# A change to a kernel

A Trainium2 kernel in raw Bass. Each change is traced through the code before it is run; then its result is given, and at the end why.

## The inputs

The reference program's inputs, by name, type and shape:

~~~text
L0_attn_query: float32 [1, 1024, 256]
L0_attn_kv_k: float32 [32, 128, 256]
L0_attn_kv_v: float32 [32, 128, 256]
L0_attn_Wq: float32 [256, 256]
L0_attn_Wo: float32 [256, 256]
L0_ffn_router_w: float32 [8, 256]
L0_ffn_w1: float32 [8, 256, 64]
L0_ffn_w2: float32 [8, 64, 256]
L0_ffn_w3: float32 [8, 256, 64]
L0_c: float32 [1, 256]
L0_wmod: float32 [256, 1536]
L1_attn_key: float32 [2, 256, 256]
L1_attn_value: float32 [2, 256, 256]
L1_attn_Wqkv: float32 [768, 256]
L1_attn_Wproj: float32 [256, 256]
L1_attn_bproj: float32 [256]
L1_ffn_ln1_w: float32 [256]
L1_ffn_ln2_w: float32 [256]
L1_ffn_wq: float32 [256, 2048]
L1_ffn_wk: float32 [256, 2048]
L1_ffn_wv: float32 [256, 2048]
L1_ffn_wo: float32 [2048, 256]
L1_ffn_gate_w: float32 [16, 256]
L1_ffn_eg_w: float32 [16, 176, 256]
L1_ffn_eu_w: float32 [16, 176, 256]
L1_ffn_ed_w: float32 [16, 256, 176]
L1_ffn_sg_w: float32 [352, 256]
L1_ffn_su_w: float32 [352, 256]
L1_ffn_sd_w: float32 [256, 352]
L1_c: float32 [1, 256]
L1_wmod: float32 [256, 1536]
~~~

## The kernel

This version passes the check below. Parts that the changes do not touch are left out, as marked.

~~~python
from contextlib import ExitStack
import numpy as np
import concourse.bass as bass
from concourse import mybir
F32 = mybir.dt.float32
BF16 = mybir.dt.bfloat16
F32R = mybir.dt.float32r
ALU = mybir.AluOpType
ACT = mybir.ActivationFunctionType
AX = mybir.AxisListType
P = 128
T = 1024
TT = T // P
D = 256
DC = D // P
H = 16
HD = 16
QH = 512
STRIP = 64
# ... lines 20 to 25 stand in the diff
        ctx.callback(self.end)
    def end(self):
        for s in self.cleared:
            self.nc.release_semaphore(s)
        numbers = [s.num for s in self.sems]
        self.nc.clear_and_free_semaphores(self.sems)
        self.cleared[:] = [self.nc.alloc_semaphore(name=f"{self.tag}_held{n}", num=n) for n in numbers]
    def sb(self, name, shape, dt=F32):
        return self.ctx.enter_context(self.nc.sbuf_tensor(f"{self.tag}_{name}", shape, dt))
    def sem(self, name):
        self.sems.append(self.nc.alloc_semaphore(name=f"{self.tag}_{name}"))
        return self.sems[-1]
    def block(self):
        return self.ctx.enter_context(self.nc.Block())
CLEARED = []
def head_groups(first, last):
    return [(c, max(first, 8 * c), min(last, 8 * c + 8)) for c in range(DC) if max(first, 8 * c) < min(last, 8 * c + 8)]
def load_sums(eng, o4, o_dram, first, last, loaded):
    for c, lo, hi in head_groups(first, last):
# ... lines 45 to 52 stand in the diff
        self.shift = 6
        self.turn_at = nkt - 6
        self.nch = nkt * P // 1024
        self.ring = 3
        self.group = 4
        self.pring = 2 * self.group
        self.groups = nkt // self.group
        self.us = 2 * H
        self.chunks = self.us * self.steps
        self.early = 2
        self.room = room = Room(nc, ctx, tag, CLEARED)
        sb, sem = room.sb, room.sem
        self.k_in = sb("k_in", [P, self.per_strip], F32)
        self.k_rows = sb("k_rows", [P, nb, self.per_strip], F32R)
        self.q_rows = sb("q_rows", [P, nb, T], F32R)
        self.v_in = sb("v_in", [P, nkt * HD], F32)
        self.v_ext = sb("v_ext", [P, nb, nkt, 32], F32)
        self.probs = sb("probs", [P, self.pring, QH], F32)
        self.o_out = sb("o_out", [P, 2, QH], F32)
        self.max_part = sb("max_part", [P, 2, 4, self.nch], F32)
# ... lines 73 to 80 stand in the diff
        self.k_split = sem("k_split")
        self.q_loaded = [sem(f"q_loaded{b}") for b in range(nb)]
        self.v_loaded = sem("v_loaded")
        self.v_ready = sem("v_ready")
        self.zeros_ready = sem("zeros_ready")
        self.v_const = sem("v_const")
        self.s1_full = sem("s1_full")
        self.s1_free = sem("s1_free")
        self.neg_ready = sem("neg_ready")
        self.max_steps = sem("max_steps")
# ... lines 91 to 97 stand in the diff
        self.o_full = sem("o_full")
        self.o_stored = [sem(f"o_stored{b}") for b in range(2)]
        self.o4_loaded = sem("o4_loaded")
    def filling(self, j):
        return j + (j >= self.turn_at)
    def bank_of(self, n):
        return 4 + n % self.ring
    def strip_of(self, j, rows):
        return slice(STRIP * (j % 2), STRIP * (j % 2) + rows)
    def load_k(self, sp, h):
        keys = self.k_dram[HD * h:HD * h + HD, :]
        for n in range(2):
            part = keys[:, n * self.per_strip:(n + 1) * self.per_strip]
            at = STRIP * n
            sp.dma_start(self.k_in[at:at + 2 * HD, :],
                         part.unsqueeze(0).broadcast_to([2, HD, self.per_strip])).then_inc(self.k_loaded, 16)
            sp.dma_start(self.k_in[at + LOW_K:at + MROW, :], part).then_inc(self.k_loaded, 16)
    def load_v(self, sp, h):
        sp.dma_start(self.v_in[:, :], self.v_dram[h, :, :]).then_inc(self.v_loaded, 16)
    def split_keys(self, pool, h):
        b = h % self.nb
        pool.wait_ge(self.k_loaded, 64 * (h + 1))
        pool.tensor_tensor(self.k_rows[:, b, :], self.k_in[:, :], self.zeros[:, 0:1].broadcast_to([P, self.per_strip]),
                           ALU.add).then_inc(self.k_high, 1)
        pool.wait_ge(self.k_high, h + 1)
        for s in range(2):
            low = slice(STRIP * s + LOW_K, STRIP * s + MROW)
            pool.tensor_tensor(self.k_rows[low, b, :], self.k_in[low, :], self.k_rows[low, b, :],
                               ALU.subtract).then_inc(self.k_split, 1)
        pool.wait_ge(self.k_split, 2 * h + 2)
    def copy_v(self, pool, h):
        b = h % self.nb
        pool.wait_ge(self.v_loaded, 16 * (h + 1))
        if h >= self.nb:
            pool.wait_ge(self.o_full, 2 * (h - self.nb + 1))
        v = self.v_in[:, :].rearrange("p (k d) -> p k d", d=HD)
        z = self.zeros[:, :].rearrange("p (k d) -> p k d", d=HD)
        pool.tensor_tensor(self.v_ext[:, b, :, 0:HD], v, z, ALU.add).then_inc(self.v_ready, 1)
    def prefetch(self, block):
        @block.gpsimd
        def _(pool):
# ... lines 139 to 144 stand in the diff
        def _(sp):
            sp.wait_ge(self.k_set, 1)
            self.load_k(sp, 0)
            self.load_v(sp, 0)
    def run(self, block, load_q, q_loads, o4):
        psum, nkt, nb, steps, groups, group, us = self.psum, self.nkt, self.nb, self.steps, self.groups, self.group, self.us
        q_rows, k_rows = self.q_rows, self.k_rows
        ahead = steps + self.shift
        def heads_split(u):
# ... lines 154 to 165 stand in the diff
            for h in range(1, self.early + 1):
                sp.wait_ge(self.k_split, 2 * h)
                self.load_k(sp, h)
# ... lines 169 to 179 stand in the diff
                    load_q(sp, q_rows[:, h % nb, :], h + nb, self.q_loaded[h % nb])
                while sent < min(H, heads_split(u) + 1):
                    sp.wait_ge(self.k_split, 2 * sent)
                    self.load_k(sp, sent)
                    sp.wait_ge(self.v_ready, sent)
                    self.load_v(sp, sent)
                    sent += 1
                if u == us - 3:
                    for n in range(2):
                        sp.wait_ge(self.o_stored[n], 16 * (H - 1))
                    load_sums(sp, o4, self.o_dram, 0, H - 1, self.o4_loaded)
            for n in range(2):
                sp.wait_ge(self.o_stored[n], 16 * H)
            sp.wait_ge(self.o4_loaded, 16 * 4 * len(head_groups(0, H - 1)))
        @block.gpsimd
        def _(pool):
            def split_max(u):
                n = u % 2
# ... lines 198 to 213 stand in the diff
                self.copy_v(pool, h)
            done = self.early
            split_max(0)
            for u in range(us):
                if u + 1 < us:
                    split_max(u + 1)
                for h in range(done, heads_split(u)):
                    self.copy_v(pool, h)
                    self.split_keys(pool, h)
                done = heads_split(u)
        @block.tensor
        def _(pe):
            def first_wait(n):
                u, c = n // steps, n % steps
                if n >= 2:
                    pe.wait_ge(self.s1_free, n - 1)
                if c == 0 and u % 2 == 0:
                    h = u // 2
                    pe.wait_ge(self.q_loaded[h % nb], 16 * q_loads * (h // nb + 1))
                    pe.wait_ge(self.k_split, 2 * h + 2)
            def first_half(n, s):
                u, c = n // steps, n % steps
                b, half, qt, ch = (u // 2) % nb, u % 2, c // self.nch, c % self.nch
                q0, k0 = half * QH + qt * P, ch * 512
                rows = self.strip_of(s, MROW)
                return pe.matmul(psum[:, 2 * (n % 2) + s, :], q_rows[rows, b, q0:q0 + P], k_rows[rows, b, k0:k0 + 512],
                                 start=True, stop=True)
            def bank_free(u, n):
                if n < self.ring:
                    u, n = u - 1, n + nkt + 1
                if u < 0:
                    return
                if n - self.ring == self.turn_at:
                    if u + 1 < us:
                        pe.wait_ge(self.row_ready, u + 2)
                else:
# ... lines 250 to 260 stand in the diff
                pe.wait_ge(self.exp_done, u * nkt + group * (n + 1))
                if n == 0:
                    if u > 0:
                        pe.wait_ge(self.o_full, u)
                    pe.wait_ge(self.v_ready, u // 2 + 1)
                for j in range(group * n, group * (n + 1)):
                    g, block_at = j % 4, (j % 2) * (nkt // 2) + j // 2
                    mm = pe.matmul(psum[32 * g:32 * g + 32, 7, :], self.v_ext[:, b, block_at, :], self.probs[:, j % self.pring, :],
                                   start=(j < 4), stop=(j >= nkt - 4))
                mm.then_inc(self.pv_done, 1)
# ... lines 271 to 282 stand in the diff
                two = one + 1
                second_wait(u, j)
                second_wait(u, j + 1)
                second_chunk(u, j)
                second_chunk(u, j + 1)
                if one < self.chunks:
                    first_wait(one)
                    first_half(one, 0)
                    first_half(one, 1).then_inc(self.s1_full, 1)
                if j + 2 == self.turn_at and u + 1 < us:
                    turn_maxima(u + 1)
                second_wait(u, j + 2)
                second_chunk(u, j + 2)
                if two < self.chunks:
                    first_wait(two)
                    first_half(two, 1)
                    first_half(two, 0).then_inc(self.s1_full, 1)
                second_wait(u, j + 3)
                second_chunk(u, j + 3)
# ... lines 302 to 310 left out
            for u in range(us):
                for g in range(groups):
                    slot(u, g)
            pv_group(us - 1, groups - 1)
        @block.vector
        def _(dve):
            def first_pass_chunk(n):
                u, c = n // steps, n % steps
                dve.wait_ge(self.s1_full, n + 1)
                dve.tensor_reduce(self.max_part[:, u % 2, c // self.nch, c % self.nch:c % self.nch + 1],
                                  psum[:, 2 * (n % 2):2 * (n % 2) + 2, :], AX.XY, ALU.max).then_inc(self.s1_free, 1)
                if c == steps - 1:
                    dve.wait_ge(self.s1_free, n + 1)
                    if u >= 2:
                        dve.wait_ge(self.max_ready, u - 1)
                    dve.tensor_reduce(self.neg_max[:, u % 2, :], self.max_part[:, u % 2, :, :], AX.X, ALU.max,
                                      negate=True).then_inc(self.neg_ready, 1)
            def take_sums(u):
                half = u % 2
                dve.wait_ge(self.pv_done, (u + 1) * groups)
                if u >= 2:
                    dve.wait_ge(self.o_stored[half], 16 * (u // 2))
                dve.tensor_copy(self.o_out[:, half, :], psum[:, 7, :]).then_inc(self.o_full, 1)
# ... lines 334 to 339 stand in the diff
                for s in range(steps):
                    if s == 2 and u > 0:
                        take_sums(u - 1)
                    n = u * steps + s + ahead
                    if n < self.chunks:
                        first_pass_chunk(n)
            take_sums(us - 1)
        @block.scalar
# ... lines 348 to 356 stand in the diff
                for j in range(nkt):
                    p = u * nkt + j
                    if j == self.turn_at and u + 1 < us:
                        put_row(u + 1)
                    act.wait_ge(self.s2_full, p + 1)
                    if p >= self.pring and p % group == 0:
                        act.wait_ge(self.pv_done, (p - self.pring) // group + 1)
                    act.activation(self.probs[:, p % self.pring, :], psum[:, self.bank_of(self.filling(j)), :],
                                   ACT.Exp).then_inc(self.exp_done, 1)
LN_EPS = 1e-5
RMS_EPS = 1e-6
def setup(nc, psum, c_dram, wmod_dram, ident_dram, ident, ident_bf, mod_col, mod_row, gates, x_dram, x, extra_dram, extra, attention):
    with ExitStack() as ctx:
        r = Room(nc, ctx, "setup", CLEARED)
        c_sb = r.sb("c", [P, 2 * DC])
        wmod = r.sb("wmod", [P, 2, DC, 6 * D])
        c_loaded, x_loaded, id_loaded = r.sem("c_loaded"), r.sem("x_loaded"), r.sem("id_loaded")
        w_loaded = [r.sem(f"w_loaded{i}") for i in range(2)]
        block = r.block()
        @block.sync
        def _(sp):
            sp.dma_start(c_sb[:, :], c_dram).then_inc(c_loaded, 16)
            sp.dma_start(ident[:, :], ident_dram).then_inc(id_loaded, 16)
# ... lines 380 to 383 left out
        modulation(r, block, psum, c_sb, c_loaded, wmod, w_loaded, ident, id_loaded, ident_bf, mod_col, mod_row, gates)
        attention.prefetch(block)
# ... lines 386 to 393 left out
def modulation(r, block, psum, c_sb, c_loaded, wmod, w_loaded, ident, id_loaded, ident_bf, mod_col, mod_row, gates):
    cols = [(0, 0), (0, 1), (0, 3), (0, 4), (1, 0), (1, 1)]
    rows = [(0, 2), (0, 5), (1, 2), (1, 5), (1, 3), (1, 4)]
# ... lines 397 to 409 left out
    def _(act):
# ... lines 411 to 413 left out
        act.activation(ident_bf[:, :], ident[:, :], ACT.Copy).then_inc(id_cast, 1)
        act.wait_ge(id_cast, 1)
    @block.vector
    def _(dve):
        dve.memset(ones[:, :], 1.0).then_inc(ones_ready, 1)
        dve.wait_ge(exp_ready, 1)
        dve.tensor_scalar(c_den[:, :], c_exp[:, :], 1.0, None, ALU.add).then_inc(silu_steps, 1)
# ... lines 421 to 429 left out
    def _(dve):
# ... lines 431 to 433 left out
        for i, (_, v) in enumerate(cols):
            if v in (1, 4):
                dve.tensor_scalar(mod_col[:, 2 * i:2 * i + 2], mod_col[:, 2 * i:2 * i + 2], 1.0, None,
                                  ALU.add).then_inc(gate_steps, 1)
# ... lines 438 to 444 left out
        dve.tensor_scalar(sign[:, :, :], sign2[:, :, :], -1.0, None, ALU.add).then_inc(gate_steps, 1)
# ... lines 446 to 448 left out
        dve.tensor_scalar(mod_row[:, 5, :], mod_row[:, 5, :], 1.0, None, ALU.add).then_inc(gate_steps, 1)
        dve.wait_ge(gate_steps, 10)
    @block.tensor
    def _(pe):
        pe.wait_ge(silu_steps, 3)
        pe.wait_ge(wide_ready, 4)
        for l in range(2):
# ... lines 456 to 466 left out
            for i, (layer, v) in enumerate(rows):
# ... lines 468 to 473 left out
def normalise(nc, psum, tag, x, ident, rms, scale_col, bias_col, h_t, h_bf=None, scale_row=None, bias_row=None,
              h_nat=None, loads=()):
    two = scale_row is not None
    with ExitStack() as ctx:
        r = Room(nc, ctx, tag, CLEARED)
# ... lines 479 to 494 left out
        def _(dve):
# ... lines 496 to 500 left out
            def statistics(src, rms, eps, nth):
# ... lines 502 to 507 left out
                if rms:
                    step(dve.tensor_tensor(sq[:, :], mv[:, :, 0], mv[:, :, 0], ALU.mult))
                    step(dve.tensor_tensor(sq[:, :], sq[:, :], mv[:, :, 1], ALU.add))
# ... lines 511 to 513 left out
                dve.tensor_scalar(var[:, :], v, eps, None, ALU.add).then_inc(var_ready, 1)
                dve.wait_ge(std_ready, nth)
                step(dve.reciprocal(rstd[:, :], std[:, :]))
            def scaled(dst, src, rms, t):
                if rms:
                    return dve.tensor_scalar(dst[:, t, :], src[:, t, :], rstd[:, t:t + 1], None, ALU.mult)
                return dve.tensor_scalar(dst[:, t, :], src[:, t, :], mv[:, t, 0:1], rstd[:, t:t + 1],
                                         ALU.subtract, ALU.mult)
            src = x
            if two:
                statistics(x, False, LN_EPS, 1)
                for t in range(TT):
                    dve.scalar_tensor_tensor(xs[:, t, :], x[:, t, :], mv[:, t, 0:1], scale_row, ALU.subtract,
                                             ALU.mult).then_inc(steps, 1)
                done[0] += TT
                for t in range(TT):
                    dve.wait_ge(steps, done[0] - TT + t + 1)
                    dve.scalar_tensor_tensor(h_nat[:, t, :], xs[:, t, :], rstd[:, t:t + 1], bias_row, ALU.mult,
                                             ALU.add).then_inc(steps, 1)
# ... lines 533 to 544 left out
        def _(pe):
            for t in range(TT):
                pe.wait_ge(xn_ready, t + 1)
                for c in range(DC):
                    mm = pe.transpose(psum[:, 2 * c + t // 4, (t % 4) * P:(t % 4 + 1) * P],
                                      xn[:, t, c * P:(c + 1) * P], ident[:, :])
# ... lines 551 to 563 left out
def project(nc, psum, tag, h_t, w, names, q_high, q_low, q_out=None, k_out=None, v_out=None):
    with ExitStack() as ctx:
        r = Room(nc, ctx, tag, CLEARED)
# ... lines 567 to 620 left out
        def _(dve):
            for n, (i, c, half) in enumerate(pieces):
# ... lines 623 to 626 left out
                dve.scalar_tensor_tensor(q_low[:, c, cut], psum[:, 4 + n % 4, :], 0.25, q_high[:, c, cut],
                                         ALU.mult, ALU.subtract).then_inc(low_done, 1)
            dve.wait_ge(low_done, 2 * DC)
def merge_heads(nc, psum, tag, nb, o4, o_dram, den_dram, w_dram, gate, x, bias_dram=None):
    with ExitStack() as ctx:
        r = Room(nc, ctx, tag, CLEARED)
# ... lines 633 to 638 left out
        add = r.sb("add", [P, 2, 2 * D])
# ... lines 640 to 646 left out
        def _(sp):
            for g in range(4):
                sp.dma_start(den4[:, g, :], o_dram[:, 32 * g + HD, :].rearrange("h (c n) -> h c n", n=P)).then_inc(den_loaded, 16)
            load_sums(sp, o4, o_dram, H - nb, H, o_loaded)
        @block.gpsimd
        def _(pool):
            for g in (1, 2, 3):
                if g > 1:
                    pool.wait_ge(first_steps, g - 1)
                pool.tensor_tensor(o[:, 0, :], o4[:, 0, 0, :] if g == 1 else o[:, 0, :], o4[:, 0, g, :], ALU.add).then_inc(first_steps, 1)
        @block.scalar
        def _(act):
            if bias_dram is not None:
                act.dma_start(bias[:, :], bias_dram.broadcast_to([P, D])).then_inc(bias_loaded, 16)
# ... lines 661 to 664 left out
            for c in range(DC):
                act.dma_start(rec_wide[:, c, :], den_dram[8 * c:8 * c + 8, :].unsqueeze(1).broadcast_to([8, HD, T])).then_inc(wide_loaded, 16)
        @block.vector
        def _(dve):
            if bias_dram is not None:
# ... lines 670 to 672 left out
                dve.tensor_tensor(x[:, :, :], x[:, :, :], bias[:, :].unsqueeze(1).broadcast_to([P, TT, D]),
                                  ALU.add).then_inc(bias_done, 1)
                dve.wait_ge(bias_done, 2)
            dve.wait_ge(den_loaded, 64)
            dve.tensor_tensor(den[:, :], den4[:, 0, :], den4[:, 1, :], ALU.add).then_inc(den_steps, 1)
            for g in (2, 3):
                dve.wait_ge(den_steps, g - 1)
                dve.tensor_tensor(den[:, :], den[:, :], den4[:, g, :], ALU.add).then_inc(den_steps, 1)
# ... lines 681 to 683 left out
            for g in (1, 2, 3):
                if g > 1:
                    dve.wait_ge(o_steps, g - 1)
                dve.tensor_tensor(o[:, 1, :], o4[:, 1, 0, :] if g == 1 else o[:, 1, :], o4[:, 1, g, :], ALU.add).then_inc(o_steps, 1)
# ... lines 688 to 694 left out
            for i in range(TT // 2):
# ... lines 696 to 698 left out
                dve.tensor_tensor(add[:, i % 2, :].rearrange("p (a n) -> p a n", n=D),
                                  psum[:, i, :].rearrange("p (a n) -> p a n", n=D),
                                  gate.unsqueeze(1).broadcast_to([P, 2, D]), ALU.mult).then_inc(add_done, 1)
                dve.wait_ge(add_done, i + 1)
                dve.tensor_tensor(x[:, 2 * i:2 * i + 2, :], x[:, 2 * i:2 * i + 2, :],
                                  add[:, i % 2, :].rearrange("p (a n) -> p a n", n=D), ALU.add).then_inc(x_done, 1)
# ... lines 705 to 715 left out
def route(nc, psum, tag, h_t, w, ident, n_exp, top, n_rows, cw_dram):
    with ExitStack() as ctx:
        r = Room(nc, ctx, tag, CLEARED)
# ... lines 719 to 734 left out
        def _(pe):
# ... lines 736 to 741 left out
            for t in range(TT):
                mm = pe.transpose(psum[0:n_exp, 1 + t // 4, (t % 4) * P:(t % 4 + 1) * P], e[:, t, :], ident[:, :])
# ... lines 744 to 749 left out
        def _(dve):
# ... lines 751 to 758 left out
            for e_at in range(n_exp):
                for lo, hi, op in ((0, e_at, ALU.is_ge), (e_at, n_exp, ALU.is_gt)):
                    if lo < hi:
                        dve.tensor_tensor(above[:, :, e_at, lo:hi], s[:, :, lo:hi], s[:, :, e_at:e_at + 1].broadcast_to([P, TT, hi - lo]),
# ... lines 763 to 765 left out
            step(dve.tensor_reduce(rank[:, :, :], above[:, :, :, :], AX.X, ALU.add))
            step(dve.tensor_reduce(best[:, :], s[:, :, :], AX.X, ALU.max))
            dve.tensor_tensor(s[:, :, :], s[:, :, :], best[:, :].unsqueeze(2).broadcast_to([P, TT, n_exp]),
                              ALU.subtract).then_inc(less_ready, 1)
# ... lines 770 to 772 left out
            step(dve.tensor_reduce(total[:, :], e[:, :, :], AX.X, ALU.add))
            step(dve.reciprocal(total[:, :], total[:, :]))
            dve.tensor_tensor(e[:, :, :], e[:, :, :], total[:, :].unsqueeze(2).broadcast_to([P, TT, n_exp]),
# ... lines 776 to 780 left out
def experts_low(nc, psum, h_bf, w_in, w2_in, cw_dram, gate, x):
    ff, hid = 64, 512
    mt = hid // P
    with ExitStack() as ctx:
        r = Room(nc, ctx, "low", CLEARED)
# ... lines 786 to 795 left out
        add = r.sb("add", [P, 2, 2 * D])
# ... lines 797 to 803 left out
        def _(sp):
            for m in range(mt):
                for j in range(P // ff):
                    e = m * (P // ff) + j
                    sp.dma_start(cw[ff * j:ff * j + ff, m, :], cw_dram[e:e + 1, :].broadcast_to([ff, T])).then_inc(cw_loaded, 16)
# ... lines 809 to 849 left out
        def _(pool):
            for n, (m, half) in enumerate(pieces):
                cut = slice(half * 512, (half + 1) * 512)
                pool.wait_ge(hw_hi, n + 1)
                pool.tensor_tensor(hid_parts[:, 1, m, cut], hid_w[:, m, cut], hid_parts[:, 0, m, cut], ALU.subtract).then_inc(hw_lo, 1)
        @block.vector
        def _(dve):
# ... lines 857 to 871 left out
            add_gated(dve, psum, 4, y_full, add, add_done, gate, x, x_done)
def add_gated(dve, psum, bank, y_full, add, add_done, gate, x, x_done):
    for i in range(TT // 2):
# ... lines 875 to 877 left out
        dve.tensor_tensor(add[:, i % 2, :].rearrange("p (a n) -> p a n", n=D),
                          psum[:, bank + i, :].rearrange("p (a n) -> p a n", n=D),
                          gate.unsqueeze(1).broadcast_to([P, 2, D]), ALU.mult).then_inc(add_done, 1)
        dve.wait_ge(add_done, i + 1)
        dve.tensor_tensor(x[:, 2 * i:2 * i + 2, :], x[:, 2 * i:2 * i + 2, :],
                          add[:, i % 2, :].rearrange("p (a n) -> p a n", n=D), ALU.add).then_inc(x_done, 1)
    dve.wait_ge(x_done, TT // 2)
FH, FD = 16, 128
EXPERTS, TOP, HIDDEN = 16, 6, 176
# ... lines 887 to 891 left out
def wide_attention(nc, psum, t_t, qk_in, wv_in, wo_in, qk_dram, wv_dram, wo_dram, mask_dram, ident, x2):
# ... lines 893 to 901 left out
    with ExitStack() as ctx:
        r = Room(nc, ctx, "wide", CLEARED)
# ... lines 904 to 916 left out
        zero = r.sb("zero", [P, 1])
        neg_max = r.sb("neg_max", [P, TT])
# ... lines 919 to 925 left out
        sc_full, max_ready, exp_done = r.sem("sc_full"), r.sem("max_ready"), r.sem("exp_done")
# ... lines 927 to 958 left out
        def turned_to(h, i, bank):
            return turned_head * h + i + max(0, i - 4) + bank + 1
# ... lines 961 to 987 left out
        def _(pool):
            def split(it, n, each, parts, par, src, size, loaded, hi, lo, used=None):
# ... lines 990 to 993 left out
                pool.tensor_tensor(parts[:, par, 0, :], src[:, :], zero[:, :].broadcast_to([P, size]), ALU.add).then_inc(hi, 1)
                pool.wait_ge(hi, it * each + (n + 1))
                pool.tensor_tensor(parts[:, par, 1, :], src[:, :], parts[:, par, 0, :], ALU.subtract).then_inc(lo, 1)
# ... lines 997 to 1005 left out
            pool.memset(zero[:, :], 0.0).then_inc(zero_set, 1)
# ... lines 1007 to 1019 left out
        def _(pe):
# ... lines 1021 to 1024 left out
            def project(it, count, what, h, part, bank=6):
# ... lines 1026 to 1031 left out
                for k in range(DC):
                    if what != "v":
                        cut, at = slice(part * 512, (part + 1) * 512), ("qk".index(what) * DC + k) * FD
                        mm = product(psum[:, bank, :], lambda a: wqk[:, h % 2, a, at:at + FD], lambda b: t_parts[:, b, k, cut], k == 0, k == DC - 1)
                if what == "v":
                    for n in range(2):
                        t = 2 * part + n
                        for k in range(DC):
                            mm = product(psum[:, bank, n * 2 * FD:(n + 1) * 2 * FD], lambda a: t_parts[:, a, k, t * P:(t + 1) * P],
# ... lines 1041 to 1053 left out
            def turn(it, h, i):
                pe.wait_ge(exp_done, it * (2 * slots) + (slots * h + i + 1))
                for part in range(turned_banks(i)):
                    if h > 0 or i > 4 * part:
                        pe.wait_ge(pt_lo, it * (2 * turned_head) + (turned_to(h, i - 1, part) if i > 4 * part else turned_to(h - 1, slots - 1, part)))
                    for j in range(4 * part, min(4 * part + 4, i + 1)):
                        mm = pe.transpose(psum[:, 4 + part, (j % 4) * P:(j % 4 + 1) * P],
                                          probs[:, i % 2, j * P:(j + 1) * P], ident[:, :])
# ... lines 1062 to 1107 left out
        def turned_of(i, bank, part):
            return p_t[i // 4][:, part, 4 * bank:min(4 * bank + 4, i + 1), (i % 4) * P:(i % 4 + 1) * P]
        def turned_from(i, bank):
            n = min(4, i + 1 - 4 * bank)
            return psum[:, 4 + bank, 0:n * P].rearrange("p (j n) -> p j n", n=P)
        @block.scalar
        def _(act):
            def take_projection(it, count, what, h, at, bank=6):
                act.wait_ge(proj_full, it * pieces + (count + 1))
                act.activation(piece_of(what, h, at, 0), psum[:, bank, :], ACT.Copy,
                               scale=FF_SCALE if what == "q" else 1.0).then_inc(proj_hi, 1)
            def take_turned(it, h, i):
                for bank in range(turned_banks(i)):
                    act.wait_ge(turned, it * (2 * turned_head) + turned_to(h, i, bank))
                    act.activation(turned_of(i, bank, 0), turned_from(i, bank), ACT.Copy).then_inc(pt_hi, 1)
            def slot(it, p, n):
# ... lines 1124 to 1131 left out
                if tile:
                    h, i = tile
                    act.wait_ge(max_ready, it * (2 * slots) + (slots * h + i + 1))
                    act.activation(probs[:, i % 2, 0:(i + 1) * P], bank_pair(i)[:, 0:(i + 1) * P], ACT.Exp,
                                   bias=neg_max[:, i:i + 1], accum_out=den[:, h % 2, i:i + 1]).then_inc(exp_done, 1)
# ... lines 1137 to 1144 left out
        def _(dve):
            def take_projection(it, count, what, h, at, bank=6):
                dve.wait_ge(proj_hi, it * pieces + (count + 1))
                dve.scalar_tensor_tensor(piece_of(what, h, at, 1), psum[:, bank, :], FF_SCALE if what == "q" else 1.0,
                                         piece_of(what, h, at, 0), ALU.mult, ALU.subtract).then_inc(proj_lo, 1)
            def add_wo(it, h, pair):
# ... lines 1151 to 1154 left out
                for n in range(2):
                    t = 2 * pair + n
                    dve.scalar_tensor_tensor(x2[:, t, :], psum[:, 7, n * D:(n + 1) * D], rec[:, par, t:t + 1],
                                             x2[:, t, :], ALU.mult, ALU.add).then_inc(wo_taken, 1)
# ... lines 1159 to 1162 left out
            def take_turned(it, h, i):
                for bank in range(turned_banks(i)):
                    dve.wait_ge(pt_hi, it * (2 * turned_head) + turned_to(h, i, bank))
                    dve.tensor_tensor(turned_of(i, bank, 1), turned_from(i, bank), turned_of(i, bank, 0), ALU.subtract).then_inc(pt_lo, 1)
            def slot(it, p, n):
                tile, piece, past, use = tile_of(p - 1, n), piece_in(p - 1, n), tile_of(p - 3, n), bank7(p - 1, n)
                if tile:
                    h, i = tile
                    dve.wait_ge(sc_full, it * (2 * slots) + (slots * h + i + 1))
                    dve.tensor_reduce(neg_max[:, i:i + 1], bank_pair(i)[:, 0:(i + 1) * P], AX.X, ALU.max,
                                      negate=True).then_inc(max_ready, 1)
# ... lines 1174 to 1177 left out
                if use and use[1] == "av":
                    dve.wait_ge(ao_hi, it * 4 + (2 * use[0] + use[2] + 1))
                    dve.tensor_tensor(ao[:, 1, :], psum[:, 7, :], ao[:, 0, :], ALU.subtract).then_inc(ao_lo, 1)
# ... lines 1181 to 1183 left out
            for half in range(2):
                for c in range(DC):
                    cut = slice(half * 512, (half + 1) * 512)
                    dve.wait_ge(t_hi, half * DC + c + 1)
                    dve.tensor_tensor(t_parts[:, 1, c, cut], t_t[:, c, cut], t_parts[:, 0, c, cut], ALU.subtract).then_inc(t_lo, 1)
# ... lines 1189 to 1192 left out
            dve.tensor_copy(id_bf[:, :], ident[:, :]).then_inc(const_ready, 1)
            walk(dve, slot)
            dve.wait_ge(wo_taken, FH * slots)
def experts_high(nc, psum, t_t, gu_in, dn_in, gu_dram, down_dram, cw_dram, ident, x2, gate, x, out_dram):
# ... lines 1197 to 1200 left out
    with ExitStack() as ctx:
        r = Room(nc, ctx, "high", CLEARED)
# ... lines 1203 to 1229 left out
        def _(sp):
            for n in range(UT):
# ... lines 1232 to 1241 left out
                parts = [(0, cut, first), (cut, P, first + 1)] if cut < P else [(0, P // 2, first), (P // 2, P, first)]
                for lo, hi, e in parts:
                    sp.dma_start(cw[lo:hi, par, :], cw_dram[e:e + 1, :].broadcast_to([hi - lo, T])).then_inc(cw_loaded[par], 16)
# ... lines 1245 to 1250 left out
        def _(pe):
# ... lines 1252 to 1285 left out
            for t in range(TT):
                for c in range(DC):
                    mm = pe.transpose(psum[:, t // 2, (t % 2) * D + c * P:(t % 2) * D + (c + 1) * P],
                                      y_t[:, c, t * P:(t + 1) * P], ident[:, :])
# ... lines 1290 to 1325 left out
        def _(pool):
            def split(it, n):
                par = n % 2
                pool.wait_ge(gu_hi, it * 2 + (n + 1))
                pool.tensor_tensor(gu[:, par, 1, :], gu_in[:, par, :], gu[:, par, 0, :], ALU.subtract).then_inc(gu_lo, 1)
                pool.wait_ge(dn_hi, it * 2 + (n + 1))
                pool.tensor_tensor(dn[:, par, 1, :], dn_in[:, par, :], dn[:, par, 0, :], ALU.subtract).then_inc(dn_lo, 1)
# ... lines 1333 to 1336 left out
            pool.tensor_tensor(x2[:, :, :], x2[:, :, :], gate.unsqueeze(1).broadcast_to([P, TT, D]), ALU.mult).then_inc(x2_added, 1)
            pool.wait_ge(x2_added, 1)
            pool.tensor_tensor(x[:, :, :], x[:, :, :], x2[:, :, :], ALU.add).then_inc(x2_added, 1)
        @block.vector
        def _(dve):
            def position(it, k):
# ... lines 1343 to 1350 left out
                dve.tensor_tensor(hid_parts[:, k % 4, 1, :], hid[:, k % 2, :], hid_parts[:, k % 4, 0, :], ALU.subtract).then_inc(hid_lo, 1)
            for half in range(2):
                for c in range(DC):
                    dve.wait_ge(t_hi, DC * half + c + 1)
                    cut = slice(half * 512, (half + 1) * 512)
                    dve.tensor_tensor(t_parts[:, 1, c, cut], t_t[:, c, cut], t_parts[:, 0, c, cut], ALU.subtract).then_inc(t_lo, 1)
            walk(dve, position)
            dve.wait_ge(x2_added, 2)
            for i in range(TT // 2):
                g = gated[:, i % 2, :].rearrange("p (a n) -> p a n", n=D)
                dve.wait_ge(y_turned, 2 * i + 2)
                dve.tensor_tensor(g, psum[:, i, :].rearrange("p (a n) -> p a n", n=D),
                                  gate.unsqueeze(1).broadcast_to([P, 2, D]), ALU.mult).then_inc(gated_done, 1)
                dve.wait_ge(gated_done, i + 1)
                dve.tensor_tensor(x[:, 2 * i:2 * i + 2, :], x[:, 2 * i:2 * i + 2, :], g, ALU.add).then_inc(x_done, 1)
def adaln_two_layers(nc, i, out):
    CLEARED.clear()
    with ExitStack() as ctx:
        def sb(name, shape, dt=F32):
            return ctx.enter_context(nc.sbuf_tensor(name, shape, dt))
        def scratch(name, shape, dt=F32):
            return nc.dram_tensor(name, shape, dt, kind="Internal").ap()
        psum = ctx.enter_context(nc.psum_tensor("psum", [P, 8, 512], F32))
        x = sb("x", [P, TT, D])
        h_t = sb("h_t", [P, DC, T])
        ident = sb("ident", [P, P])
        ident_bf = sb("ident_bf", [P, P], BF16)
        mod_col = sb("mod_col", [P, 12])
        mod_row = sb("mod_row", [P, 6, D])
        gates = sb("gates", [P, 4, D])
        nk0 = 4096
        q1 = scratch("q1", [H, MROW, T])
        k1 = scratch("k1", [D, T])
        v1 = scratch("v1", [H, P, TT * HD])
        o0 = scratch("o0", [H, P, T])
        o1 = scratch("o1", [H, P, T])
        den0 = scratch("den0", [H, T])
        den1 = scratch("den1", [H, T])
        cw0 = scratch("cw0", [8, T])
        cw1 = scratch("cw1", [EXPERTS + 2, T])
        ln_w = sb("ln_w", [P, 2 * DC])
        def chunks(src):
            return src.rearrange("(c p) n -> p c n", p=P)
# ... lines 1394 to 1400 stand in the diff
                    at = HD * (h % 8)
                    for n in range(2):
                        for m, src in enumerate((q_high, q_low, q_high)):
                            row = STRIP * n + HD * m
                            sp.dma_start(rows[row:row + HD, :].bitcast(F32), src[at:at + HD, h // 8, :].bitcast(F32)).then_inc(loaded, 16)
                with ExitStack() as front:
                    setup(nc, psum, i["c"], i["wmod"], i["ident"], ident, ident_bf, mod_col, mod_row, gates, i["x"], x,
                          i["ln_w"], ln_w[:, :], attention)
                    wq = front.enter_context(nc.sbuf_tensor("wq", [P, DC, 1, D], F32))
                    normalise(nc, psum, "n0", x, ident, False, mod_col[:, 2:4], mod_col[:, 0:2], h_t,
                              loads=[(wq[:, :, 0, :], chunks(i["wq0"]))])
                    project(nc, psum, "p0", h_t, wq, 1, q_high, q_low)
                with nc.Block() as block:
                    attention.run(block, load_q, 6, o4)
            merge_heads(nc, psum, "m0", 1, o4, o0, den0, i["wo0"], gates[:, 0, :], x)
        with ExitStack() as part:
            h_bf = part.enter_context(nc.sbuf_tensor("h_bf", [P, DC, T], BF16))
            w_router = part.enter_context(nc.sbuf_tensor("w_router0", [P, DC, 8], F32))
            w_up = part.enter_context(nc.sbuf_tensor("w_up", [P, 2, DC, 512], F32))
            w_down = part.enter_context(nc.sbuf_tensor("w_down", [P, 4, D], F32))
            normalise(nc, psum, "n1", x, ident, False, mod_col[:, 6:8], mod_col[:, 4:6], h_t, h_bf,
                      loads=[(w_router[:, :, :], chunks(i["router0"])),
                             (w_up[:, 0, :, :], chunks(i["w1"])), (w_up[:, 1, :, :], chunks(i["w3"])),
                             (w_down[:, :, :], chunks(i["w2"]))])
            route(nc, psum, "r0", h_t, w_router, ident, 8, 2, 8, cw0)
            experts_low(nc, psum, h_bf, w_up, w_down, cw0, gates[:, 1, :], x)
        with ExitStack() as part:
            wqkv = part.enter_context(nc.sbuf_tensor("wqkv", [P, DC, 3, D], F32))
            normalise(nc, psum, "n2", x, ident, False, mod_col[:, 10:12], mod_col[:, 8:10], h_t,
                      loads=[(wqkv[:, :, :, :].rearrange("p c i n -> p c (i n)"), chunks(i["wqkv1"]))])
            q_high = part.enter_context(nc.sbuf_tensor("q_high1", [P, DC, T], F32R))
            q_low = part.enter_context(nc.sbuf_tensor("q_low1", [P, DC, T], F32R))
            project(nc, psum, "p1", h_t, wqkv, 3, q_high, q_low, q1, k1, v1)
# ... lines 1434 to 1440 stand in the diff
                with nc.Block() as block:
                    attention.prefetch(block)
                    attention.run(block, load_q, 2, o4)
            merge_heads(nc, psum, "m1", 1, o4, o1, den1, i["wproj1"], gates[:, 2, :], x, i["bproj"])
        with ExitStack() as part:
            x2 = part.enter_context(nc.sbuf_tensor("x2", [P, TT, D], F32))
            qk_in = part.enter_context(nc.sbuf_tensor("qk_in", [P, 2 * DC * FD], F32))
            wv_in = part.enter_context(nc.sbuf_tensor("wv_in", [P, 2 * DC * FD], F32))
            wo_in = part.enter_context(nc.sbuf_tensor("wo_in", [P, D], F32))
            normalise(nc, psum, "n3", x, ident, True, ln_w[:, 0:2], None, h_t, None, mod_row[:, 5, :], mod_row[:, 4, :], x2,
                      [(qk_in[:, :], i["wqk2"][0, :, :]), (wv_in[:, :], i["wv2"][0, :, :]), (wo_in[:, :], i["wo2"][0, :, :])])
            wide_attention(nc, psum, h_t, qk_in, wv_in, wo_in, i["wqk2"], i["wv2"], i["wo2"], i["mask"], ident, x2)
            gu_in = part.enter_context(nc.sbuf_tensor("gu_in", [P, 2, 2 * DC * P], F32))
            dn_in = part.enter_context(nc.sbuf_tensor("dn_in", [P, 2, D], F32))
            w_router = part.enter_context(nc.sbuf_tensor("w_router1", [P, DC, EXPERTS], F32))
            normalise(nc, psum, "n4", x2, ident, True, ln_w[:, 2:4], None, h_t,
                      loads=[(w_router[:, :, :], chunks(i["router1"])), (gu_in[:, 0, :], i["w_gu"][0]), (dn_in[:, 0, :], i["w_dn"][0])])
            route(nc, psum, "r1", h_t, w_router, ident, EXPERTS, TOP, EXPERTS + 2, cw1)
            experts_high(nc, psum, h_t, gu_in, dn_in, i["w_gu"], i["w_dn"], cw1, ident, x2, gates[:, 3, :], x, out)
def laid_out(a):
# ... lines 1461 to 1463 left out
    pad = np.zeros((UT * P - UNITS, D), np.float32)
# ... lines 1465 to 1475 left out
    out = {
# ... lines 1477 to 1479 left out
        "ident": np.eye(P, dtype=np.float32),
        "mask": np.where(order[None, :] > order[:, None], np.float32(-1e30), np.float32(0)).astype(np.float32),
        "k0": turned(a["L0_attn_kv_k"].reshape(-1, D)),
        "v0": a["L0_attn_kv_v"].reshape(-1, P, H, HD).transpose(2, 1, 0, 3).reshape(H, P, -1),
# ... lines 1484 to 1505 left out
~~~

## The check

Each version is built for the chip and then run in the instruction-level simulator with its race detector on. The run must end, and the outputs must be finite and agree with the reference within bounds. A version can fail by a data race, a semaphore race, a deadlock, NaN or inf, wrong values, a read of memory that it has not written, or a refusal by the build. The simulator fills memory that was never written with NaN and refuses most reads of bytes that still belong to an earlier tile.

## Change 1, to the kernel above

~~~diff
--- before.py
+++ after.py
@@ -20,6 +20,7 @@
 MROWS = 3
 LOW_K, MROW = 32, 48
 SROWS = MROW + MROWS
+QMAX_ROWS = STRIP + SROWS
 class Room:
     def __init__(self, nc, ctx, tag, cleared):
         self.nc, self.ctx, self.tag, self.cleared, self.sems = nc, ctx, tag, cleared, []
@@ -45,8 +46,8 @@
         for g in range(4):
             eng.dma_start(o4[HD * (lo - 8 * c):HD * (hi - 8 * c), c, g, :], o_dram[lo:hi, 32 * g:32 * g + HD, :]).then_inc(loaded, 16)
 class Attention:
-    def __init__(self, nc, ctx, psum, ident_bf, tag, nkt, nb, k_dram, v_dram, o_dram):
-        self.nc, self.psum, self.ident_bf, self.nkt, self.nb = nc, psum, ident_bf, nkt, nb
+    def __init__(self, nc, ctx, psum, ident, ident_bf, tag, nkt, nb, k_dram, v_dram, o_dram):
+        self.nc, self.psum, self.ident, self.ident_bf, self.nkt, self.nb = nc, psum, ident, ident_bf, nkt, nb
         self.k_dram, self.v_dram, self.o_dram = k_dram, v_dram, o_dram
         self.per_strip = nkt * P // 2
         self.steps = nkt // 2
@@ -73,8 +74,9 @@
         self.zeros = sb("zeros", [P, nkt * HD], F32)
         self.neg_max = sb("neg_max", [P, 2, 4], F32)
         self.max_rest = sb("max_rest", [P, 4], F32)
-        self.max_bf = sb("max_bf", [P, 2, 4, 4], BF16)
-        self.max_row = sb("max_row", [P, 2, QH], F32)
+        self.max_bf = sb("max_bf", [P, 2, 4, 2, STRIP], BF16)
+        self.q_max = sb("q_max", [P, 2, QH], F32R)
+        self.ident_r = sb("ident_r", [P, P], F32R)
         self.k_set = sem("k_set")
         self.k_loaded = sem("k_loaded")
         self.k_high = sem("k_high")
@@ -91,7 +93,8 @@
         self.max_ready = sem("max_ready")
         self.turned = sem("turned")
         self.row_ready = sem("row_ready")
-        self.rows_loaded = [sem(f"rows_loaded{n}") for n in range(2)]
+        self.q_set = sem("q_set")
+        self.turn_const = sem("turn_const")
         self.s2_full = sem("s2_full")
         self.exp_done = sem("exp_done")
         self.pv_done = sem("pv_done")
@@ -139,6 +142,7 @@
             pool.memset(self.k_in[:, :], 1.0).then_inc(self.k_set, 1)
             pool.wait_ge(self.k_set, 1)
             pool.memset(self.zeros[:, :], 0.0).then_inc(self.zeros_ready, 1)
+            pool.memset(self.q_rows[:, :, :].bitcast(F32), 0.0).then_inc(self.q_set, 1)
             pool.wait_ge(self.zeros_ready, 1)
             self.split_keys(pool, 0)
         @block.sync
@@ -154,12 +158,7 @@
             return min(H, self.early + u + 1, nb + u // 2)
         @block.sync
         def _(sp):
-            def send_maxima(u):
-                b, half = (u // 2) % nb, u % 2
-                sp.wait_ge(self.row_ready, u + 1)
-                for s in range(2):
-                    sp.dma_start(q_rows[STRIP * s + MROW:STRIP * s + SROWS, b, half * QH:(half + 1) * QH].bitcast(F32),
-                                 self.max_row[0:MROWS, u % 2, :]).then_inc(self.rows_loaded[u % 2], 16)
+            sp.wait_ge(self.q_set, 1)
             load_q(sp, q_rows[:, 0, :], 0, self.q_loaded[0])
             for h in range(1, nb):
                 load_q(sp, q_rows[:, h, :], h, self.q_loaded[h])
@@ -169,11 +168,8 @@
                 sp.wait_ge(self.v_ready, h)
                 self.load_v(sp, h)
             sent = self.early + 1
-            send_maxima(0)
             for u in range(us):
                 h, half = u // 2, u % 2
-                if u + 1 < us:
-                    send_maxima(u + 1)
                 sp.wait_ge(self.o_full, u + 1)
                 sp.dma_start(self.o_dram[h, :, half * QH:(half + 1) * QH], self.o_out[:, half, :]).then_inc(self.o_stored[half], 16)
                 if half == 1 and h + nb < H:
@@ -198,16 +194,20 @@
                 pool.wait_ge(self.neg_ready, u + 1)
                 if u >= 2:
                     pool.wait_ge(self.turned, u - 1)
-                neg, bf, zero = self.neg_max[:, n, :], self.max_bf[:, n, :, :], self.zeros[:, 0:4]
-                pool.tensor_tensor(bf[:, :, 0], neg, zero, ALU.add).then_inc(self.max_steps, 1)
+                bf = self.max_bf[:, n, :, :, :]
+                neg = self.neg_max[:, n, :].unsqueeze(2).broadcast_to([P, 4, 2])
+                rest = self.max_rest[:, :].unsqueeze(2).broadcast_to([P, 4, 2])
+                zero = self.zeros[:, 0:8].rearrange("p (t s) -> p t s", s=2)
+                pool.tensor_tensor(bf[:, :, :, MROW], neg, zero, ALU.add).then_inc(self.max_steps, 1)
                 pool.wait_ge(self.max_steps, u * 3 + 1)
-                pool.tensor_tensor(self.max_rest[:, :], neg, bf[:, :, 0], ALU.subtract).then_inc(self.max_steps, 1)
+                pool.tensor_tensor(self.max_rest[:, :], self.neg_max[:, n, :], bf[:, :, 0, MROW], ALU.subtract).then_inc(self.max_steps, 1)
                 pool.wait_ge(self.max_steps, u * 3 + 2)
-                pool.tensor_tensor(bf[:, :, 1], self.max_rest[:, :], zero, ALU.add).then_inc(self.max_steps, 1)
+                pool.tensor_tensor(bf[:, :, :, MROW + 1], rest, zero, ALU.add).then_inc(self.max_steps, 1)
                 pool.wait_ge(self.max_steps, u * 3 + 3)
-                pool.tensor_tensor(bf[:, :, 2], self.max_rest[:, :], bf[:, :, 1], ALU.subtract).then_inc(self.max_ready, 1)
+                pool.tensor_tensor(bf[:, :, :, MROW + 2], rest, bf[:, :, :, MROW + 1], ALU.subtract).then_inc(self.max_ready, 1)
                 pool.wait_ge(self.max_ready, u + 1)
             pool.wait_ge(self.v_const, 2)
+            pool.wait_ge(self.turn_const, 2)
             self.copy_v(pool, 0)
             for h in range(1, self.early):
                 self.split_keys(pool, h)
@@ -250,11 +250,16 @@
                     j = n - self.ring - (n - self.ring > self.turn_at)
                     pe.wait_ge(self.exp_done, u * nkt + j + 1)
             def turn_maxima(u):
+                b, half, bank = (u // 2) % nb, u % 2, self.bank_of(self.turn_at)
                 bank_free(u - 1, self.turn_at)
+                if u == 0:
+                    pe.wait_ge(self.turn_const, 2)
+                pe.matmul(psum[0:QMAX_ROWS, bank, :], self.ident_r[0:STRIP + MROW, 0:QMAX_ROWS],
+                          q_rows[0:STRIP + MROW, b, half * QH:(half + 1) * QH], start=True, stop=False)
                 pe.wait_ge(self.max_ready, u + 1)
                 for t in range(4):
-                    mm = pe.matmul(psum[0:MROWS, self.bank_of(self.turn_at), t * P:(t + 1) * P], self.max_bf[:, u % 2, t, 0:MROWS],
-                                   self.ident_bf[:, :], start=True, stop=True)
+                    parts = self.max_bf[:, u % 2, t, :, :].rearrange("p s r -> p (s r)")
+                    mm = pe.matmul(psum[0:QMAX_ROWS, bank, t * P:(t + 1) * P], parts[:, 0:QMAX_ROWS], self.ident_bf[:, :], start=False, stop=(t == 3))
                 mm.then_inc(self.turned, 1)
             def pv_group(u, n):
                 b = (u // 2) % nb
@@ -271,12 +276,11 @@
             def second_wait(u, j):
                 bank_free(u, self.filling(j))
                 if j == 0:
-                    pe.wait_ge(self.rows_loaded[u % 2], 32 * (u // 2 + 1))
+                    pe.wait_ge(self.row_ready, u + 1)
             def second_chunk(u, j):
-                b, half = (u // 2) % nb, u % 2
-                k0, rows = (j // 2) * P, self.strip_of(j, SROWS)
+                b, k0, rows = (u // 2) % nb, (j // 2) * P, self.strip_of(j, SROWS)
                 pe.matmul(psum[:, self.bank_of(self.filling(j)), :], k_rows[rows, b, k0:k0 + P],
-                          q_rows[rows, b, half * QH:(half + 1) * QH], start=True, stop=True).then_inc(self.s2_full, 1)
+                          self.q_max[rows, u % 2, :], start=True, stop=True).then_inc(self.s2_full, 1)
             def slot(u, g):
                 j = group * g
                 one = u * steps + 2 * g + ahead
@@ -334,6 +338,8 @@
             dve.memset(self.v_ext[:, :, :, :], 0.0).then_inc(self.v_const, 1)
             dve.wait_ge(self.v_const, 1)
             dve.memset(self.v_ext[:, :, :, HD:HD + 1], 1.0).then_inc(self.v_const, 1)
+            dve.memset(self.max_bf[:, :, :, :, :], 0.0).then_inc(self.turn_const, 1)
+            dve.tensor_copy(self.ident_r[:, :], self.ident[:, :]).then_inc(self.turn_const, 1)
             for n in range(ahead):
                 first_pass_chunk(n)
             for u in range(us):
@@ -348,9 +354,7 @@
         def _(act):
             def put_row(u):
                 act.wait_ge(self.turned, u + 1)
-                if u >= 2:
-                    act.wait_ge(self.rows_loaded[u % 2], 32 * (u // 2))
-                act.activation(self.max_row[0:MROWS, u % 2, :], psum[0:MROWS, self.bank_of(self.turn_at), :],
+                act.activation(self.q_max[0:QMAX_ROWS, u % 2, :], psum[0:QMAX_ROWS, self.bank_of(self.turn_at), :],
                                ACT.Copy).then_inc(self.row_ready, 1)
             put_row(0)
             for u in range(us):
@@ -1394,7 +1398,7 @@
         with ExitStack() as part:
             o4 = part.enter_context(nc.sbuf_tensor("o4_0", [P, DC, 4, T], F32))
             with ExitStack() as core:
-                attention = Attention(nc, core, psum, ident_bf, "a0", nk0 // P, 3, i["k0"], i["v0"], o0)
+                attention = Attention(nc, core, psum, ident, ident_bf, "a0", nk0 // P, 3, i["k0"], i["v0"], o0)
                 q_high = core.enter_context(nc.sbuf_tensor("q_high", [P, DC, T], F32R))
                 q_low = core.enter_context(nc.sbuf_tensor("q_low", [P, DC, T], F32R))
                 def load_q(sp, rows, h, loaded):
@@ -1434,7 +1438,7 @@
         with ExitStack() as part:
             o4 = part.enter_context(nc.sbuf_tensor("o4_1", [P, DC, 4, T], F32))
             with ExitStack() as core:
-                attention = Attention(nc, core, psum, ident_bf, "a1", T // P, 6, k1, v1, o1)
+                attention = Attention(nc, core, psum, ident, ident_bf, "a1", T // P, 6, k1, v1, o1)
                 def load_q(sp, rows, h, loaded):
                     for n in range(2):
                         sp.dma_start(rows[STRIP * n:STRIP * n + MROW, :].bitcast(F32), q1[h, :, :]).then_inc(loaded, 16)
~~~

### Trace

1. Hunks in order.
- `QMAX_ROWS = 64 + 51 = 115`.
- `Attention` takes `ident`.
- Buffers: `max_row` goes, `max_bf` becomes [P,2,4,2,64] BF16, and `q_max` [P,2,512] and `ident_r` [P,P] are new, both F32R.
- Semaphores: the two `rows_loaded` go; `q_set` and `turn_const` come.
- `prefetch`: Pool memsets `q_rows`.
- SP: `send_maxima` goes; a wait on `q_set` comes.
- Pool: `split_max` writes columns 48, 49, 50 of both strip copies, and Pool waits `turn_const` before `split_max(0)`.
- PE `turn_maxima`: one F32R matmul of `q_rows` through `ident_r`, then four bf16 matmuls with `start=False`, in bank `bank_of(turn_at)`.
- `second_wait`/`second_chunk`: wait `row_ready`, read `q_max`.
- DVE: memset of `max_bf`, copy into `ident_r`.
- ACT `put_row`: copies 115 rows to `q_max`, without the `rows_loaded` wait.
- Both constructors are updated.

2. Space. In layer 0 the attention buffers come to k_in 8192, k_rows 24576, q_rows 12288, v_in 2048, v_ext 12288, probs 16384, o_out 4096, max_part 128, zeros 2048, neg_max and max_rest 48, q_max 4096, max_bf 2048 and ident_r 512, which is 88752 bytes. With o4 32768, q_high and q_low 16384 and the outer tensors 27456 this is 165360. `wmod` and `c` in setup add 24592, giving 189952 against about 212992. Other setup buffers are left out, so no full total exists; growth is only 2496 bytes.

3. Row mapping. `self.ident_r[0:112, 0:115]` against `q_rows[0:112, ...]` contracts K=112 and gives M=115, N=512, exactly one bank. Output rows 0..47 and 64..111 are q; rows 48..63 are whatever `q_rows` holds there; rows 112..114 are zero. The bf16 stationary is `"p s r -> p (s r)"` cut at 115: s=0 puts the parts at 48..50, s=1 at 64+48=112..114. Every other column is zero. `second_chunk` reads 0..50 and 64..114, matching `k_rows`, whose rows 48..50 carry ones from the `k_in` memset. The mapping holds.

4. Could rows 48..63 of `q_rows` be NaN, poisoning the identity product? `load_q` writes only `MROW` = 48 rows of each strip. The new `pool.memset(self.q_rows[:, :, :]...)` covers all partitions and all nb slots. SP waits `q_set >= 1` before any q load, and PE waits `q_loaded`, so memset, load and read form a chain. In layer 1 `prefetch` shares the block with `run`, and the same chain holds.

5. Does PE hold `q_loaded` when `turn_maxima` reads q before its `max_ready` wait? Layer 1: steps=4, ahead=10. In slot(u,0), first-pass chunks before u*4+10 are already issued, while unit u+1 begins at u*4+4; its `first_wait` has run. Layer 0: steps=16, ahead=22, the same. The call for u=0 stands in left-out lines, but its `max_ready >= 1` needs all of unit 0's chunks from PE, so it must follow `first_wait(0)` or the old version would have hung.

6. Reload of `q_rows`: SP loads head h+nb after `o_full >= u+1`, half 1. That follows unit u's PV, issued after its first pass and its turn. The Trainium skill states that matmuls complete in program order, so these readers are done.

7. PSUM flags. The first matmul's `start=True` clears the bank in all four quadrants (115 rounds to 128) and sets bits on all 512 columns. The four `start=False` matmuls write columns 0..127 up to 384..511 and each adds once. In the PSUM rules flags 0 add where the bit is set, and `last_mm` changes nothing, so stop only at t=3 still leaves right data. Both kinds start at row 0 and output partition 0, so no different row tiles meet in the bank.

8. Who owns that bank? turn_at=26 or 2, both bank 6. Layer 0, turn(1): `bank_free(0, 26)` waits `exp_done >= 24`, covering fill 23. Layer 1, turn(1): `bank_free(0, 2)` goes to u=-1 and returns; could turn(0) still be being read by ACT? `second_wait(0, 0)` came before and waits `row_ready >= 1`, which is that read's completion. For turn(2), layer 1: `bank_free(1, 2)` becomes (0, 11), n-3=8, j=7, `exp_done >= 8`. The next fill after the turn, n=turn_at+3, waits `row_ready >= u+2`. No unordered access remains.

9. Removed waits. `rows_loaded` guarded `max_row` against DMA reads, and PE against unfinished rows. Now ACT overwrites `q_max` slot u%2, last read by second chunks of u-2. `act.wait_ge(self.turned, u + 1)` needs turn(u), issued inside unit u-1 behind every chunk of u-2. For u=2, turned 3 comes in unit 1, after unit 0. The last, put_row(31), is issued in unit 30, after unit 29. PE's read waits `row_ready >= u+1`. Both directions are ordered.

10. `max_bf`: DVE's memset and the `ident_r` copy give `turn_const` 2. Pool waits 2 before `split_max(0)`; PE waits 2 in turn 0. DVE issues them before the first-pass work Pool needs, so there is no cycle. Reuse of slot u%2 waits `turned >= u-1`, the turn of u-2. `max_rest` is [P,4], its broadcast [P,4,2], zeros likewise; each dependent Pool step waits on `max_steps` 3u+1, +2, +3. The next unit's overwrite follows `max_ready >= u+1`.

11. Operands. Pool touches only SBUF; `tensor_tensor` patterns have at most two free dims. The `max_bf` memset has four free dims, contiguous. ACT reads fp32 PSUM and writes SBUF. Is odd M=115 legal for F32R, and may F32R and bf16 share a group? The Trainium skill does not say; M here is the stationary count, while the moving count is 512. This remains a residual risk.

12. Values. q_high and q_low are already F32R, 1.0 times them plus zeros is the same number, and each bf16 part enters a zero element. The ACT copy to F32R loses nothing new, so the scores match the former ones.

13. Deadlock. `row_ready` for u+1 comes from ACT at j=turn_at of unit u, needing turn(u+1) and earlier exps. PE needs only `exp_done` 24 or fewer of that unit, or the previous unit's, before it. Chunks for `max_ready` are already issued. The cycle is open.

14. Forecast: no fault follows from the printed lines. The riskiest access is the overwrite of `q_max` with its DMA wait removed; `act.wait_ge(self.turned, u + 1)` closes it. What is left is a builder rule on the new F32R matmul. The version is expected to pass.

Verdict before the run: it passes the check (chance of passing: 84 in 100).

### Result

The version passed the check. It also gave the right result on a Trainium2 chip.

## Why change 1 passed

A near version produced NaN or inf:

~~~text
NonfiniteError: dt.float32@psum_set+2048:[[4096, 128], [1, 512]]_acted has 1071 nonfinite elements, 1.63421630859375%
~~~

From that version to this one:

~~~diff
--- before.py
+++ after.py
@@ -21,5 +21,5 @@
 LOW_K, MROW = 32, 48
 SROWS = MROW + MROWS
-TOP = STRIP + SROWS
+QMAX_ROWS = STRIP + SROWS
 class Room:
     def __init__(self, nc, ctx, tag, cleared):
@@ -208,5 +208,5 @@
                 pool.wait_ge(self.max_ready, u + 1)
             pool.wait_ge(self.v_const, 2)
-            pool.wait_ge(self.turn_const, 3)
+            pool.wait_ge(self.turn_const, 2)
             self.copy_v(pool, 0)
             for h in range(1, self.early):
@@ -254,11 +254,11 @@
                 bank_free(u - 1, self.turn_at)
                 if u == 0:
-                    pe.wait_ge(self.turn_const, 3)
-                pe.matmul(psum[0:TOP, bank, :], self.ident_r[0:STRIP + MROW, 0:TOP],
+                    pe.wait_ge(self.turn_const, 2)
+                pe.matmul(psum[0:QMAX_ROWS, bank, :], self.ident_r[0:STRIP + MROW, 0:QMAX_ROWS],
                           q_rows[0:STRIP + MROW, b, half * QH:(half + 1) * QH], start=True, stop=False)
                 pe.wait_ge(self.max_ready, u + 1)
                 for t in range(4):
                     parts = self.max_bf[:, u % 2, t, :, :].rearrange("p s r -> p (s r)")
-                    mm = pe.matmul(psum[0:TOP, bank, t * P:(t + 1) * P], parts[:, 0:TOP], self.ident_bf[:, :], start=False, stop=(t == 3))
+                    mm = pe.matmul(psum[0:QMAX_ROWS, bank, t * P:(t + 1) * P], parts[:, 0:QMAX_ROWS], self.ident_bf[:, :], start=False, stop=(t == 3))
                 mm.then_inc(self.turned, 1)
             def pv_group(u, n):
@@ -339,5 +339,4 @@
             dve.wait_ge(self.v_const, 1)
             dve.memset(self.v_ext[:, :, :, HD:HD + 1], 1.0).then_inc(self.v_const, 1)
-            dve.memset(self.q_max[:, :, :].bitcast(F32), 0.0).then_inc(self.turn_const, 1)
             dve.memset(self.max_bf[:, :, :, :, :], 0.0).then_inc(self.turn_const, 1)
             dve.tensor_copy(self.ident_r[:, :], self.ident[:, :]).then_inc(self.turn_const, 1)
@@ -356,5 +355,5 @@
             def put_row(u):
                 act.wait_ge(self.turned, u + 1)
-                act.activation(self.q_max[0:TOP, u % 2, :], psum[0:TOP, self.bank_of(self.turn_at), :],
+                act.activation(self.q_max[0:QMAX_ROWS, u % 2, :], psum[0:QMAX_ROWS, self.bank_of(self.turn_at), :],
                                ACT.Copy).then_inc(self.row_ready, 1)
             put_row(0)
~~~

The most fragile part is the row count of the turned block. `QMAX_ROWS = STRIP + SROWS` is 115 and has to be 115 when `turn_maxima` and `put_row` run. Python looks a module name up at call time, and the file later binds `EXPERTS, TOP, HIDDEN = 16, 6, 176`.

The near version called its constant `TOP`, so inside both functions it was 6. The identity product, the four bf16 products and the ACT copy then covered rows 0 to 5 only. None of the negated-maximum rows 48..50 and 112..114 reached `q_max`. Its extra memset had zeroed the rest, so those reads were finite zeros. `second_chunk` therefore gave scores from six q rows on strip 0 with no maximum subtracted.

The message fits. The partition stride of 4096 elements is eight banks of 512, so offset 2048 is bank 4, and 1071 of 65536 outputs is 1.634 %. Likely the `ACT.Exp` of a strip 0 fill overflowed; the message does not name the instruction.

In the passing version nothing printed rebinds `QMAX_ROWS`. With 115 rows every `q_max` row that `second_chunk` reads is written, so the memset is unnecessary and `turn_const` correctly counts 2. The deciding rule is Python name binding, seen in the code.

The trace in hindsight. The forecast was right. Step 3 decided it: with 115 rows, the maxima land on 48..50 and 112..114, which `second_chunk` reads; step 10 matches `turn_const` 2 to two increments. The trace took 115 from the definition and never asked whether a later module line rebinds the name, which is what broke the near version. Step 5 rests on left-out lines for the place of the u=0 call. The result settles step 11's doubt: the build took the F32R matmul with 115 stationary columns and the mixed F32R and bf16 group, and the chip run gave the right result.

To carry over. When a change adds a module-level constant used inside functions, search the whole file for a later binding of the same name, and evaluate slices with the value it has at call time.
